# A change to a kernel

A Trainium2 kernel in raw Bass. Each change is traced through the code before it is run; then its result is given, and at the end why.

## The inputs

From the reference program:

~~~python
kernel_name = 'mk_adaln_d1_jaxref_r4_5d569c'
~~~

The reference program's inputs, by name, type and shape:

~~~text
L0_attn_x: float32 [4, 2048, 256]
L0_attn_head_dim_mask: int32 [128]
L0_attn_w_q: float32 [256, 128]
L0_attn_w_k: float32 [256, 128]
L0_attn_w_v: float32 [256, 128]
L0_attn_w_o: float32 [128, 256]
L0_ffn_shared_gate: float32 [512, 256]
L0_ffn_shared_up: float32 [512, 256]
L0_ffn_shared_down: float32 [256, 512]
L0_ffn_gate_w: float32 [8, 256, 512]
L0_ffn_up_w: float32 [8, 256, 512]
L0_ffn_down_w: float32 [8, 512, 256]
L0_ffn_router_w: float32 [8, 256]
L0_ffn_routing_bias: float32 [8]
L0_c: float32 [4, 256]
L0_wmod: float32 [256, 1536]
~~~

## The kernel

This version passes the check below. Parts that the changes do not touch are left out, as marked.

~~~python
from contextlib import ExitStack
from itertools import chain
import numpy as np
import concourse.bass as bass
from concourse import mybir
F32 = mybir.dt.float32
F32R = mybir.dt.float32r
BF16 = mybir.dt.bfloat16
I32 = mybir.dt.int32
U32 = mybir.dt.uint32
ALU = mybir.AluOpType
ACT = mybir.ActivationFunctionType
AX_X = mybir.AxisListType.X
P = 128
# ... lines 15 to 17 left out
def product(pe, out, l_hi, l_lo, r_hi, r_lo, first=True, last=True):
# ... lines 19 to 21 left out
def hold(eng, d, semaphore, value):
    eng.wait_ge(semaphore, value)
    eng.sem_inc(d.passed, 1)
def attention_phase(nc, d, x, cT_in, wmod, wqkv, wo, mask, router_w, router_bias):
    NB, S, H = x.shape
    D = P
    HC = H // P
    NT = S // P
    GQ = 256
    NG = S // GQ
    ALL = NB * NG
    SCALE = float(D) ** -0.5
    PAIR = 1024
    HALF = NT // 2
    RING = 3 * HALF
    QS = NG + 1
    with ExitStack() as ctx:
        sb = lambda n, s, t: ctx.enter_context(nc.sbuf_tensor(n, s, t))
        sem = lambda n: ctx.enter_context(nc.semaphore(n))
# ... lines 41 to 43 left out
        y_bank = ctx.enter_context(nc.psum_tensor("y_bank", [P, 512], F32))
        rows, ident = d.mod_rows, d.ident
        W = d.piece
        region = lambda n, s, t, o: nc.alloc_sbuf_tensor_at(n, s, t, offset=o)
        at = lambda k: d.z_at + 4 * S * k
# ... lines 49 to 52 left out
        at = lambda k: d.w_shared_at + 4 * k
# ... lines 54 to 66 left out
        piece_raw = sb("piece_raw", [P, W], F32)
# ... lines 68 to 70 left out
        assert nc.sbuf_base >= d.h0_at + 4 * (d.steps // len(d.groups) + 3) * d.row
        wo_hi = sb("wo_hi", [P, 2, H], F32R)
        assert nc.sbuf_base >= d.h0_at + 8 * (d.steps // len(d.groups)) * d.row
        XR = sb("XR", [P, 3, 2, H], F32)
# ... lines 75 to 81 left out
        wmod_rows = region("wmod_rows", [P, 2, HC, 512], F32, d.z_at + 4 * S * 5)
        wmod_sb = flat[:, 0:HC * 6 * H].rearrange("p (k n) -> p k n", k=HC)
# ... lines 84 to 89 stand in the diff
        negmax = sb("negmax", [P, 2], F32)
        esum = sb("esum", [P, 2, 2, 2], F32)
        den = sb("den", [P, 2, 2], F32)
        rden = sb("rden", [P, 2, 2], F32)
        pT_hi = sb("pT_hi", [P, RING, GQ], F32R)
        pT_lo = sb("pT_lo", [P, RING, GQ], F32R)
        early_hi = pT_hi[:, 0:NT, :].rearrange("p (m c) q -> p m c q", c=HC)
        early_lo = pT_lo[:, 0:NT, :].rearrange("p (m c) q -> p m c q", c=HC)
        assert nc.sbuf_base <= d.xT_at
        qT_hi = sb("qT_hi", [P, QS, GQ], F32R)
# ... lines 100 to 105 stand in the diff
        x_in = [sem(f"x_in{i}") for i in range(3)]
        xr_in = [sem(f"xr_in{i}") for i in range(3)]
# ... lines 108 to 121 left out
        y_mm, x1_done = sem("y_mm"), sem("x1_done")
# ... lines 123 to 152 left out
        def store(sp, G):
# ... lines 154 to 156 left out
            if G + 3 < ALL:
                sp.wait_ge(d.stats1_done, 2 * G + 2)
# ... lines 159 to 164 left out
        def _(sp):
# ... lines 166 to 169 left out
                sp.dma_start(XS[:, m % 3], x_v[m // NG, :, t:t + 2, :]).then_inc(x_in[m % 3], 16)
            def load_piece(i):
# ... lines 172 to 179 stand in the diff
            chunk(0)
            chunk(1)
# ... lines 182 to 186 left out
            sp.dma_start(d.mod_d.rearrange("o (b k n) -> (o b) k n", b=NB, k=2), row_buf).then_inc(rows_moved, 16)
            sp.wait_ge(rows_moved, 16)
            sp.dma_start(rows[:, :, :],
                         d.mod_d.rearrange("o (b n) -> o b n", b=NB)[:, :, 0:3 * H].to_broadcast([P, NB, 3 * H])
# ... lines 191 to 197 left out
            for G in range(ALL):
# ... lines 199 to 212 left out
                if G == NG * (NB - 1) + 5:
# ... lines 214 to 216 left out
                    sp.dma_start(d.w_shared[:].bitcast(F32), d.w_parts[0].rearrange("p a n -> p (a n)")
                                 ).then_inc(d.shared_ready, 16)
# ... lines 219 to 222 left out
        def _(pool):
            d.set_constants(pool)
            def reciprocal_deviation(m):
                pool.wait_ge(stats_done, 4 * m + 4)
                pool.tensor_scalar(veps[:, m % 3, :], mv[:, m % 3, :, 1], EPS, None, ALU.add).then_inc(rstd_done, 1)
# ... lines 228 to 230 left out
            def normalise(m):
                pool.wait_ge(rstd_done, 2 * m + 2)
                for t in range(2):
                    pool.tensor_scalar(XS[:, m % 3, t, :], XS[:, m % 3, t, :], mv[:, m % 3, t, 0:1],
                                       rstd[:, m % 3, t:t + 1], ALU.subtract, ALU.mult).then_inc(xhat_done, 1)
# ... lines 236 to 240 left out
            def bounded(gate, n):
                pool.tensor_scalar(sign[:], gate, 0.0, 2.0, ALU.is_ge, ALU.mult).then_inc(row_fix, 1)
# ... lines 243 to 245 left out
                pool.tensor_tensor(gate, gate, sign[:], ALU.mult).then_inc(row_fix, 1)
                pool.wait_ge(row_fix, n + 3)
                pool.tensor_scalar(gate, gate, FLOOR, None, ALU.max).then_inc(row_fix, 1)
                pool.wait_ge(row_fix, n + 4)
                pool.tensor_tensor(gate, gate, sign[:], ALU.mult).then_inc(row_fix, 1)
                pool.wait_ge(row_fix, n + 5)
            def output_weights(b):
                if b >= 2:
                    pool.wait_ge(y_mm, NG * (b - 1))
                pool.tensor_tensor(wo_gated[:], wo_masked[:], rows[:, b, 0:H], ALU.mult).then_inc(wo_split, 1)
# ... lines 256 to 269 left out
            pool.tensor_scalar(row_buf[:, 1, 0:H], row_buf[:, 1, 0:H], 1.0, None, ALU.add).then_inc(row_fix, 1)
# ... lines 271 to 273 left out
            pool.wait_ge(rows_moved, 32)
# ... lines 275 to 283 stand in the diff
                if m > NG + 1:
# ... lines 285 to 418 left out
        def _(pe):
# ... lines 420 to 535 left out
            def project(G):
# ... lines 537 to 546 left out
                mm.then_inc(y_mm, 1)
# ... lines 548 to 589 left out
        def _(dve):
# ... lines 591 to 597 left out
            def normalise(m):
                dve.wait_ge(rstd_done, 2 * m + 2)
                for t in range(2):
                    dve.tensor_scalar(XS[:, m % 3, t, :], XS[:, m % 3, t, :], mv[:, m % 3, t, 0:1],
                                      rstd[:, m % 3, t:t + 1], ALU.subtract, ALU.mult).then_inc(xhat_done, 1)
# ... lines 603 to 611 left out
            def values_queries_low(m):
# ... lines 613 to 617 left out
                dve.scalar_tensor_tensor(out=lo, in0=vq_home(m)[:, GQ:2 * GQ], scalar=SCALE, in1=hi.bitcast(F32),
                                         op0=ALU.mult, op1=ALU.subtract).then_inc(vq_lo_done, 1)
            def queries_low(m):
                dve.wait_ge(vq_hi_done, 2 * m + 1)
                hi, lo = q_of(m)
                dve.scalar_tensor_tensor(out=lo, in0=vq_home(m)[:, GQ:2 * GQ], scalar=SCALE, in1=hi.bitcast(F32),
                                         op0=ALU.mult, op1=ALU.subtract).then_inc(vq_lo_done, 1)
# ... lines 625 to 631 left out
            dve.tensor_scalar(ce[:], ce[:], 1.0, None, ALU.add).then_inc(silu_c, 1)
# ... lines 633 to 635 left out
            dve.tensor_tensor(cT[:], cT[:], ce[:], ALU.mult).then_inc(silu_c, 1)
# ... lines 637 to 641 left out
            dve.tensor_scalar(mod_cols[:, 1], cols[:, 1], 1.0, None, ALU.add).then_inc(mod_fix, 1)
# ... lines 643 to 653 left out
            dve.tensor_scalar(wo_masked[:], wo_raw, mask_f[:], None, ALU.mult).then_inc(w_split, 1)
# ... lines 655 to 681 left out
            def denominators(G):
                dve.wait_ge(exp_done, 4 * G + 4)
                dve.tensor_reduce(den[:, G % 2, :], esum[:, G % 2, :, :], AX_X, ALU.add).then_inc(den_done, 1)
# ... lines 685 to 689 left out
            def residual(G):
                dve.wait_ge(y_mm, G + 1)
                dve.wait_ge(den_done, 2 * G + 2)
                dve.wait_ge(xr_in[G % 3], 16 * (G // 3 + 1))
                for c in range(2):
                    tile = XR[:, G % 3, c, :]
                    dve.scalar_tensor_tensor(out=tile, in0=y_bank[:, H * c:H * c + H],
                                             scalar=rden[:, G % 2, c:c + 1], in1=tile,
                                             op0=ALU.mult, op1=ALU.add).then_inc(x1_done, 1)
            def residual_statistics(G):
                for c in range(2):
                    dve.wait_ge(x1_done, 2 * G + c + 1)
                    dve.bn_stats(d.stats1[:, 2 * G + c, :], XR[:, G % 3, c, :]).then_inc(d.stats1_done, 1)
# ... lines 703 to 706 left out
            for G in range(ALL):
# ... lines 708 to 717 left out
                for b in range(NB - 1):
                    if G == NG * (b + 1) + 2:
                        dve.wait_ge(d.stats1_done, 2 * NG * (b + 1))
# ... lines 721 to 767 left out
def gated_blocks(ctx, nc, d, tag, count, H, I):
    HC, IC = H // P, I // P
    HALF_IC = IC // 2
    f = Namespace()
    sb = lambda n, s, t: ctx.enter_context(nc.sbuf_tensor(f"{tag}_{n}", s, t))
    sem = lambda n: ctx.enter_context(nc.semaphore(f"{tag}_{n}"))
    f.bank = [ctx.enter_context(nc.psum_tensor(f"{tag}_bank{i}", [P, 512], F32)) for i in range(8)]
    g_bank, u_bank, a_bank, x_bank = f.bank[0:4]
    f.y_bank = f.bank[4:6]
# ... lines 777 to 785 left out
    f.gate_mm, f.up_mm, f.silu_done, f.prod_done = sem("gate_mm"), sem("up_mm"), sem("silu_done"), sem("prod_done")
    f.aT_mm, f.aT_hi_done, f.aT_lo_done = sem("aT_mm"), sem("aT_hi_done"), sem("aT_lo_done")
    f.y_mm, f.y_out = sem("y_mm"), sem("y_out")
    of_two = x_bank[:, 0:2 * HC * P].rearrange("p (c t n) -> p c t n", c=HC, t=2)
# ... lines 790 to 795 left out
    def up_home(k):
        return (u_bank, a_bank)[k % 2]
    def pe_turn_rows(pe, m, columns, rows, ready, value, free=None, taken=0):
        pe.wait_ge(ready, value)
# ... lines 800 to 806 left out
    def pe_turn_two(pe, m, rows, ready, value):
        pe.wait_ge(ready, value)
# ... lines 809 to 814 left out
    def pe_pair_gate_up(pe, m, k, weights, up_free, value, beside=iter(())):
# ... lines 816 to 819 left out
        for out, hi, lo, done in ((g_bank, *weights[0], f.gate_mm), (up_home(k), *weights[1], f.up_mm)):
            if done is f.up_mm and inside(value - 1, count):
                pe.wait_ge(up_free, value)
# ... lines 823 to 835 left out
    def pe_pair_down(pe, t, homes, weights, parts=(0, 1)):
        hi, lo = weights[2]
        for half in parts:
            a_hi, a_lo = aT_home(homes[half])
            for i in range(HALF_IC):
                c = HALF_IC * half + i
                o = 2 * P * i + P * t
                mm = product(pe, f.y_bank[t][:, 0:H], a_hi[:, o:o + P], a_lo[:, o:o + P],
                             hi(c), lo(c), c == 0, c == IC - 1)
        if parts[-1] == 1:
            mm.then_inc(f.y_mm, 1)
    def act_both_high(act, m, k):
        both_high(act, d, x_bank, m, k)
    def act_two_high(act, m, slot):
        act.wait_ge(f.xT_mm, m + 2)
        act.activation(two_rows(xT_hi, slot), of_two, ACT.Copy).then_inc(f.xT_hi_done, 2)
    def act_pair_products_high(act, m, at):
        act.wait_ge(f.prod_done, m + 1)
        act.activation(aT_home(at)[0], prod[:], ACT.Copy).then_inc(f.aT_hi_done, 1)
# ... lines 855 to 867 left out
    def dve_products(dve, m, up):
        dve.wait_ge(f.silu_done, m + 1)
        dve.wait_ge(f.up_mm, m + 1)
        if inside(m - 1, count):
            dve.wait_ge(f.aT_lo_done, m)
        dve.tensor_tensor(prod[:], silu_g[:], up[:, 0:I], ALU.mult).then_inc(f.prod_done, 1)
    f.pair_rows, f.up_home = pair_rows, up_home
    f.pe_turn_rows, f.pe_turn_two = pe_turn_rows, pe_turn_two
    f.pe_pair_gate_up, f.pe_pair_down = pe_pair_gate_up, pe_pair_down
    f.act_both_high, f.act_two_high, f.act_silu = act_both_high, act_two_high, act_silu
    f.act_pair_products_high = act_pair_products_high
    f.dve_both_low, f.dve_two_low, f.dve_products = dve_both_low, dve_two_low, dve_products
# ... lines 880 to 884 left out
    H = d.row - 4
    b = m // d.TB
    return d.mod_rows[:, b:b + d.NB // 2 + 1:d.NB // 2, k * H:k * H + H]
def both_rows(t, k):
    first = k // 2 % 2
    return t[:, first:3:2 - first, :, k % 2, :]
def normalise_rows(act, d, m):
    for part in range(2):
        n = m + d.steps * part
        act.activation(rows_at(d, m)[:, part, :], d.Z[:, d.home(n), :], ACT.Identity, scale=d.rstd[:, n:n + 1],
                       bias=d.offset[:, n:n + 1]).then_inc(d.norm_done, 1)
def scale_rows(dve, d, m):
    dve.wait_ge(d.norm_done, 2 * m + 2)
    dve.tensor_tensor(rows_at(d, m), rows_at(d, m), both_halves(d, m, 2), ALU.mult).then_inc(d.scaled_done, 1)
def shift_rows(dve, d, m):
    dve.wait_ge(d.scaled_done, m + 1)
    dve.tensor_tensor(rows_at(d, m), rows_at(d, m), both_halves(d, m, 1), ALU.add).then_inc(d.rows_ready, 1)
def turn_rows_of(pe, d, bank, m):
    HC = (d.row - 4) // P
# ... lines 904 to 916 left out
def join_statistics(dve, d, b):
# ... lines 918 to 922 left out
    dve.tensor_tensor(both, mean(0), mean(1), ALU.add).then_inc(d.moments, 1)
    dve.tensor_tensor(squares, second(0), second(1), ALU.add).then_inc(d.moments, 1)
    dve.wait_ge(d.moments, 5 * b + 3)
    dve.scalar_tensor_tensor(out=gap, in0=gap, scalar=(d.row - 4) / 4.0, in1=gap,
                             op0=ALU.mult, op1=ALU.mult).then_inc(d.moments, 1)
    dve.wait_ge(d.moments, 5 * b + 4)
    dve.tensor_tensor(squares, squares, gap, ALU.add).then_inc(d.moments, 1)
# ... lines 930 to 936 left out
def offsets(dve, d, first, last):
    tb = slice(d.TB * first, d.TB * last + d.TB)
    dve.wait_ge(d.rstd_done, 2 * last + 2)
    dve.scalar_tensor_tensor(out=d.offset[:, tb], in0=d.mean_sum[:, tb], scalar=-0.5, in1=d.rstd[:, tb],
                             op0=ALU.mult, op1=ALU.mult).then_inc(d.offset_done, 1)
# ... lines 942 to 945 left out
def columns_of(parts, lo_at, o, n):
    return lambda c: parts[:, o + n * c:o + n * c + n], lambda c: parts[:, lo_at + o + n * c:lo_at + o + n * c + n]
def ffn_phase(nc, d, out):
    E, I, W, ROW = d.E, d.I, d.piece, d.row
    H = ROW - 4
    HC, IC = H // P, I // P
    NB, NT, TB = d.NB, d.NT, d.TB
    T = P * NT
    STEPS = d.steps
    ALL = STEPS + d.extra
    B = d.blocks
    NP = d.pairs
    L0 = ALL + 2 * NP
    LATE = NT - ALL
    GROUPS = len(d.groups)
    GS = STEPS // GROUPS
    RING = d.ring
# ... lines 963 to 984 stand in the diff
    with ExitStack() as ctx:
        sb = lambda n, s, t: ctx.enter_context(nc.sbuf_tensor(n, s, t))
        sem = lambda n: ctx.enter_context(nc.semaphore(n))
        f = gated_blocks(ctx, nc, d, "f", L0 + LATE, H, I)
# ... lines 989 to 992 left out
        spare = d.spare
        SLOT = 2 * GS * ROW
        in_slot = lambda ap: ap.rearrange("p (s t h) -> p s t h", s=2, t=GS)
# ... lines 996 to 1005 stand in the diff
        late_norm = of_two(more[:, o:o + 2 * H])
        assert o + 2 * H <= SLOT
        h = more[:, SLOT:SLOT + 4 * ROW].rearrange("p (s t h) -> p s t h", s=2, t=2)
        o = SLOT + 4 * ROW
        y, late_vt = (of_two(more[:, o + 2 * H * k:o + 2 * H * k + 2 * H]) for k in range(2))
        assert o + 4 * H <= 2 * SLOT
        rstd, offset = d.rstd, d.offset
# ... lines 1013 to 1016 left out
        slots = d.w_all[:, 0, 0:SLOTS * C * H].bitcast(F32).rearrange("p (r t h) -> p r t h", r=SLOTS, t=C)
        three = lambda n, t=F32: sb(n, [P, GS, 2, E], t)
# ... lines 1019 to 1022 left out
        slot = rest
# ... lines 1024 to 1033 left out
        PLAN_GROUP = GROUPS - 4
        behind = h_rows[PLAN_GROUP % RING].rearrange("p s t h -> p (s t h)")[:, 0:B * E].rearrange(
# ... lines 1036 to 1041 left out
        free_i = sb("free_i", [1, E], I32)
        x_loaded, gate_loaded = d.x_loaded, sem("s_gate_loaded")
# ... lines 1044 to 1050 stand in the diff
        sent = [sem(f"sent{i}") for i in range(RING)]
        free_known, padded, plan = sem("free_known"), sem("padded"), sem("plan")
# ... lines 1053 to 1055 left out
        y_in = [sem(f"y_in{i}") for i in range(SLOTS)]
        y_sum = [sem(f"y_sum{i}") for i in range(SLOTS)]
        gated_done, out_done, stored = sem("gated"), sem("out_done"), sem("stored")
# ... lines 1059 to 1061 left out
        ROUTE = SCORED + 6
        PLAN = 20 + E - 1
# ... lines 1064 to 1069 stand in the diff
        def at(j):
            return slice(j, j + 1) if isinstance(j, int) else ds(j, 1)
# ... lines 1072 to 1079 left out
        def experts(eng, j):
            at_pack = at(j // 2 if isinstance(j, int) else half(j, 0))
# ... lines 1082 to 1090 left out
        def home(m):
            return m % 3 if m < ALL else (0, 3, 1, 2)[(m - ALL) % 4]
        def step_of(s):
            return STEPS + s if s < d.extra else L0 + s - d.extra
        def single_norm(s):
            return early_norm[:, s % 2, :] if s < d.extra else late_norm[:, s % 2, :]
        def single_vt(s):
            return early_vt[:, s % 2, :] if s < d.extra else late_vt[:, s % 2, :]
        def shared_count(m):
# ... lines 1100 to 1105 stand in the diff
                         .to_broadcast([P, NB, H])).then_inc(gate_loaded, 16)
            for j in range(2):
                for k in range(HC):
                    src = d.mod_d.rearrange("o (b j c p) -> p (o j) c b", b=NB, j=4, c=HC)[:, j + 1, k, :]
                    sp.dma_start(d.mod_cols[:, j, k, :], src, allow_slow_non_contiguous=True).then_inc(gate_loaded, 16)
            for semaphore, value in d.x1_stored:
                sp.wait_ge(semaphore, value)
# ... lines 1113 to 1116 left out
            sp.dma_start(d.x_rows[d.spare_row:d.spare_row + 2 * P * E, :].rearrange("(e p) h -> p e h", p=P),
                         d.pad[:].unsqueeze(1).to_broadcast([P, 2 * E, ROW])).then_inc(padded, 16)
# ... lines 1119 to 1128 stand in the diff
                sp.dma_start(d.x_rows[ds(row, 2 * P), :].rearrange("(e p) h -> p e h", p=P),
                             d.pad[:].unsqueeze(1).to_broadcast([P, 2, ROW])).then_inc(padded, 16)
            for b in range(NB):
                sp.wait_ge(x_loaded[b], 16)
# ... lines 1133 to 1140 stand in the diff
                    end = sp.value_load(d.ends_i[0:1, e - 2:e - 1], min_val=0, max_val=2 * NP)
                    hold(sp, d, f.y_mm, end + ALL)
                for k in range(PIECES):
# ... lines 1144 to 1168 stand in the diff
        def _(pool):
            d.set_tables(pool)
            deviations(pool, d, NB - 1)
            for g, (first, size) in enumerate(d.groups):
                pool.wait_ge(rows_ready, first + size)
                pool.wait_ge(placed, 2 * g + 2)
                for i in range(size):
                    for part in range(2):
                        n = STEPS * part + first + i
                        for k in range(2):
                            pool.indirect_dma_start(
                                d.x_rows, bass.IndirectOffsetOnAxis(ap=place_i[:, k, n:n + 1], axis=0),
                                h_rows[g % RING][:, part, i, :], None).then_inc(sent[g % RING], 16)
            pool.wait_ge(padded, 16 * (E + 1))
            pool.wait_ge(plan, PLAN)
            for i in range(RING):
                pool.wait_ge(sent[i], ONCE * (GROUPS // RING))
# ... lines 1186 to 1203 left out
            load(0, 0)
            load(1, 1)
# ... lines 1206 to 1212 stand in the diff
        @block.scalar
        def _(act):
            def normalise(m):
                if m % TB == 0:
                    act.wait_ge(offset_done, m // TB + 1)
                    for k in (m // TB, m // TB + NB // 2):
                        act.wait_ge(x_loaded[k], 16)
                g = m // GS
                if m % GS == 0 and g >= RING:
                    act.wait_ge(sent[g % RING], ONCE * (g // RING))
                normalise_rows(act, d, m)
            def normalise_single(s):
                if s >= 2:
                    act.wait_ge(f.xT_mm, step_of(s - 2) + 1)
                n = STEPS + s
                act.activation(single_norm(s), Z[:, d.home(n), :], ACT.Identity, scale=rstd[:, n:n + 1],
                               bias=offset[:, n:n + 1]).then_inc(single_done, 1)
            def single_high(s):
                m = step_of(s)
                b = (STEPS + s) // TB
                act.wait_ge(f.xT_mm, m + 1)
                if s == 0:
                    act.wait_ge(gate_loaded, 80)
# ... lines 1236 to 1242 left out
                act.activation(f.pair_rows(f.xT_hi, m), single_vt(s).rearrange("p (c t) -> p c t", t=P),
                               ACT.Copy).then_inc(f.xT_hi_done, 1)
# ... lines 1245 to 1250 stand in the diff
                    act.wait_ge(d.w_ready, 16 * PIECES * e + 64)
                act.activation(of_half(d.w_cur_hi, n), raw_half(e, n), ACT.Copy).then_inc(w_hi_done, 1)
            for n in range(ALL):
                if n + 3 < STEPS:
                    normalise(n + 3)
                elif n + 3 < ALL:
                    normalise_single(n + 3 - STEPS)
                if n >= 1:
                    f.act_pair_products_high(act, n - 1, home(n - 1))
# ... lines 1260 to 1262 left out
                elif n + 2 < ALL:
# ... lines 1264 to 1277 left out
            def output(j, par, t):
                act.wait_ge(f.y_mm, 2 * j + (ALL + t + 1))
# ... lines 1280 to 1326 left out
        def _(pe):
# ... lines 1328 to 1374 left out
            def down_two(j, par, e):
# ... lines 1376 to 1378 left out
                for t in range(2):
                    if inside(j - 1, NP):
                        pe.wait_ge(y_copied, 2 * j + (t - 1))
                    else:
                        pe.wait_ge(f.y_out, ALL - 1 + t)
                    f.pe_pair_down(pe, t, (home(k), home(k + 1)), (None, None, (columns(2 * W), columns(3 * W))))
            def bank_free(m):
                if m >= L0 and m - 2 < L0:
# ... lines 1387 to 1397 stand in the diff
                if 0 < n < ALL - 2:
                    turn(n + 2)
                elif n + 1 == ALL:
# ... lines 1401 to 1403 left out
                if n % GS == 1 and 1 <= n // GS <= GROUPS:
                    ranks(n // GS - 1)
# ... lines 1406 to 1408 left out
                f.pe_pair_gate_up(pe, n, n, shared_weights, f.prod_done, n - 1,
                                  chain(router(n), [lambda: turn(2)] if n == 0 else []) if routed else iter(()))
# ... lines 1411 to 1416 left out
            def step(j, par):
                if par == 0:
                    who[:] = experts(pe, j)
                last = isinstance(j, int) and j == NP - 1
# ... lines 1421 to 1434 left out
            for i in range(LATE):
                m = L0 + i
                if i + 2 < LATE:
# ... lines 1438 to 1440 left out
                elif i % 2:
                    down_pair(m - 3)
                f.pe_pair_gate_up(pe, m, m, shared_weights, f.prod_done, m - 1)
            last = L0 + LATE - 2
            for k in range(2):
                pe.wait_ge(f.aT_lo_done, last + k + 1)
# ... lines 1447 to 1453 stand in the diff
                scale_rows(dve, d, m)
# ... lines 1455 to 1461 left out
            def add_logits(n):
                dve.wait_ge(logit_turned, n // 2 + 1)
# ... lines 1464 to 1479 stand in the diff
                return h_rows[g % RING][:, :, :, H + j].rearrange("p s t -> p t s")
            three_d = lambda v: v[:, :, :, :].rearrange("p t s e -> p (t s) e")
            two_d = lambda v: v[:, :, :].rearrange("p t s -> p (t s)")
            wide = lambda v: two_d(v).unsqueeze(2).to_broadcast([P, 2 * GS, E])
            codes = d.codes[:].unsqueeze(1).to_broadcast([P, 2 * GS, E])
# ... lines 1485 to 1508 left out
            def scores(g):
                first, size = d.groups[g]
# ... lines 1511 to 1517 left out
            def place(g):
                first, size = d.groups[g]
# ... lines 1520 to 1524 left out
                for k, (pick, to) in enumerate(((pick1, riding(g, 1)), (pick2, place2[:]))):
                    routed(dve.tensor_tensor(three_d(coded), three_d(slot), three_d(pick), ALU.mult))
                    routed(dve.tensor_reduce(to, coded[:], AX_X, ALU.add))
                    dve.tensor_copy(in_group(place_i[:, k, :], first, size), to).then_inc(placed, 1)
# ... lines 1529 to 1541 left out
            def plan_counts():
                dve.wait_ge(sent[PLAN_GROUP % RING], ONCE * (PLAN_GROUP // RING + 1))
# ... lines 1544 to 1586 left out
            def tell(j, par):
# ... lines 1588 to 1590 left out
                rows_of = d.block_rows[:, at(j), :].rearrange("p o t -> p (o t)")
                dve.tensor_tensor(is_first[:, par, :], ride[:, par, :, 1], rows_of, ALU.is_equal).then_inc(told, 1)
                dve.wait_ge(told, 4 * j + 1)
                dve.scalar_tensor_tensor(out=goes_to[:, par, :], in0=is_first[:, par, :], scalar=-float(T),
                                         in1=ride[:, par, :, 0], op0=ALU.mult, op1=ALU.add).then_inc(told, 1)
                dve.tensor_tensor(score[:, par, :], is_first[:, par, :], ride[:, par, :, 3], ALU.mult).then_inc(told, 1)
                dve.wait_ge(told, 4 * j + 3)
                dve.tensor_tensor(score[:, par, :], score[:, par, :], ride[:, par, :, 2], ALU.add).then_inc(told, 1)
            def split_low(j, n, e):
                dve.wait_ge(w_hi_done, 2 * j + n + 1)
# ... lines 1601 to 1625 stand in the diff
            d.last_statistics()
            dve.wait_ge(d.stats1_done, NT)
            join_statistics(dve, d, NB - 1)
            for n in range(ALL):
                if n == 2:
# ... lines 1631 to 1638 stand in the diff
                    shared_out(n - 3)
                if n >= 1:
                    f.dve_pair_products_low(dve, n - 1, home(n - 1))
                if n + 2 < STEPS:
                    f.dve_both_low(dve, n + 2, n + 2)
                elif n + 2 < ALL:
                    single_low(n + 2 - STEPS)
                elif n + 1 == ALL:
# ... lines 1647 to 1649 left out
                if n == STEPS + 1:
                    dve.tensor_copy(free_i[:], base[0:1, GROUPS, :]).then_inc(free_known, 1)
# ... lines 1652 to 1669 left out
            def step(j, par):
                if par == 0:
                    who[:] = experts(dve, j)
                first = isinstance(j, int) and j == 0
# ... lines 1674 to 1680 stand in the diff
                    split_low(j, 1, who[1 + par])
                if inside(j + 1, NP):
# ... lines 1683 to 1685 left out
                f.dve_pair_products_low(dve, m, home(k))
# ... lines 1687 to 1690 left out
                tell(j, par)
                if inside(j + 1, NP):
# ... lines 1693 to 1726 stand in the diff
    d.minus_half = sb("minus_half", [P, 16], F32)
    d.before = sb("before", [P, P], BF16)
# ... lines 1729 to 1753 left out
        H = d.row - 4
# ... lines 1755 to 1768 left out
def layer(nc, x, mask, cT_in, wmod, wqkv, wo, shared_gate, shared_up, shared_down, router_w, router_bias,
          gate_w, up_w, down_w, out):
    d = Namespace()
    NB, S, H = x.shape
    E = router_w.shape[2]
    T = NB * S
    TOP = 2
    d.NB, d.NT, d.E = NB, T // P, E
# ... lines 1777 to 1782 left out
    I = shared_gate.shape[2]
    d.piece = H * I // P
    d.row = H + 4
    d.TB = S // P
# ... lines 1787 to 1791 left out
    d.groups = [(n, chunk) for n in range(0, d.steps, chunk)]
    d.x1 = nc.dram_tensor("x1", (T, H), F32, kind="Internal").ap()
# ... lines 1794 to 1802 stand in the diff
        sb = lambda n, s, t: ctx.enter_context(nc.sbuf_tensor(n, s, t))
        sem = lambda n: ctx.enter_context(nc.semaphore(n))
        d.mod_rows = sb("mod_rows", [P, NB, 3 * H], F32)
        d.stats1 = sb("stats1", [P, T // P, 6], F32)
        d.mean_gap, d.mean_sum, d.squares, d.rstd, d.offset = (
# ... lines 1808 to 1810 left out
        d.stats1_done = sem("stats1_done")
# ... lines 1812 to 1814 left out
        d.shared_ready = sem("shared_ready")
# ... lines 1816 to 1826 left out
        d.w_shared = nc.alloc_sbuf_tensor_at("w_shared", [P, 6 * d.piece], F32R, offset=d.w_shared_at)
        d.first_half = (0, NB // 2)
        batches = [b + NB // 2 * k for b in range(NB // 2) for k in range(2)]
        d.home = lambda n: d.TB * batches.index(n // d.TB) + n % d.TB
# ... lines 1831 to 1836 left out
        d.GS = d.steps // len(d.groups)
        slot = 2 * d.GS * d.row
        d.h0_at = base + 16 * d.piece
        d.xT_at = base + 87040
        h0 = nc.alloc_sbuf_tensor_at("h0_rows", [P, slot], F32, offset=d.h0_at)
        d.h_rows = [h0[:, 0:slot].rearrange("p (s t h) -> p s t h", s=2, t=d.GS)]
        d.xT_hi, d.xT_lo = (nc.alloc_sbuf_tensor_at(n, [P, 3, H // P, 2, P], F32R, offset=d.xT_at + 24 * H * k)
                            for k, n in enumerate(("xT_hi", "xT_lo")))
        d.norm_done, d.scaled_done, d.rows_ready = sem("norm_done"), sem("scaled_done"), sem("rows_ready")
        d.xT_mm, d.xT_hi_done, d.xT_lo_done = sem("xT_mm"), sem("xT_hi_done"), sem("xT_lo_done")
        attention_phase(nc, d, x, cT_in, wmod, wqkv, wo, mask, router_w, router_bias)
        W = d.piece
        sb("w_block", [P, 12 * W], F32)
        at = nc.sbuf_base - 48 * W
        assert at == base
# ... lines 1852 to 1857 stand in the diff
        d.more_at = nc.sbuf_base - 8 * slot
        d.consts.numbers = sb("numbers", [P, d.blocks], F32)
        d.consts.own_rows = sb("own_rows", [P, d.pairs, 2], F32)
        d.tokens = sb("tokens", [P, d.NT], F32)
# ... lines 1862 to 1865 left out
        d.I = I
        ffn_phase(nc, d, out.rearrange("b (p t) h -> b p t h", p=P))
def kernel(**inputs):
# ... lines 1869 to 1872 left out
    H = a["wmod"].shape[0]
    E, _, I = a["ffn_gate_w"].shape
# ... lines 1875 to 1901 left out
~~~

## The check

Each version is built for the chip and then run in the instruction-level simulator with its race detector on. The run must end, and the outputs must be finite and agree with the reference within bounds. A version can fail by a data race, a semaphore race, a deadlock, NaN or inf, wrong values, a read of memory that it has not written, or a refusal by the build. The simulator fills memory that was never written with NaN and refuses most reads of bytes that still belong to an earlier tile. The race detector takes semaphore waits and drains, with what follows from them, as order. Queue order serves between TensorE's matmuls and transposes, except in the row-tile case below; on another engine it does not order a compute instruction's write after an earlier compute instruction's read, whatever the distance. It also counts as data races, when nothing orders them, two engines on one PSUM bank and 32-partition quadrant, reads included; two matmuls from different row tiles of one tiling mode into one bank and quadrant; and two Pool instructions in which different Q7 cores both read or both write the same 16 partitions, the cores being counted from each operand's start partition. A wait on an engine's compute instruction covers its earlier compute instructions. Most reads of SBUF or PSUM bytes last written under another tensor's name are refused, padding included.

## Change 1, to the kernel above

~~~diff
--- before.py
+++ after.py
@@ -84,6 +84,7 @@
         w_raw = flat[:, HC * 6 * H:HC * (6 * H + 3 * D)].rearrange("p (k n) -> p k n", k=HC)
         wo_raw = flat[:, HC * (6 * H + 3 * D):HC * (6 * H + 3 * D) + H]
         row_buf = XR[0:NB, :, :, :].rearrange("p a t h -> p (a t h)")[:, 0:4 * H].rearrange("p (k n) -> p k n", k=2)
+        gate_row = sb("gate_row", [P, H], F32)
         oT_hi = sb("oT_hi", [P, GQ], F32R)
         oT_lo = sb("oT_lo", [P, GQ], F32R)
         bmax = sb("bmax", [P, 2, 3], F32)
@@ -100,6 +101,13 @@
         qT_lo = sb("qT_lo", [P, QS, GQ], F32R)
         assert nc.sbuf_base >= d.xT_at + 48 * H
         PIECES = len(d.matrices)
+        FIRST_GATED = 2
+        def of_gated(i):
+            return FIRST_GATED <= i < FIRST_GATED + NB
+        def loads_up_to(i):
+            return 16 * sum(2 if of_gated(k) else 1 for k in range(i + 1))
+        def splits_up_to(i):
+            return sum(3 if of_gated(k) else 2 for k in range(i + 1))
         piece_in, piece_split, piece_out = sem("piece_in"), sem("piece_split"), sem("piece_out")
         c_loaded, cols_loaded, rows_loaded = sem("c_loaded"), sem("cols_loaded"), sem("rows_loaded")
         w_loaded, wo_loaded = sem("w_loaded"), sem("wo_loaded")
@@ -172,8 +180,11 @@
                 if i:
                     sp.wait_ge(piece_out, 32 * i)
                 sp.dma_start(piece_raw[:], d.matrices[i]).then_inc(piece_in, 16)
+                if of_gated(i):
+                    gate = d.mod_d.rearrange("o (b n) -> o b n", b=NB)[:, i - FIRST_GATED, 3 * H:4 * H]
+                    sp.dma_start(gate_row[:], gate.to_broadcast([P, H])).then_inc(piece_in, 16)
             def store_piece(i):
-                sp.wait_ge(piece_split, 2 * i + 2)
+                sp.wait_ge(piece_split, splits_up_to(i))
                 o = W * (i % 3)
                 for part, src in enumerate((piece_hi[:].bitcast(F32), piece_raw[:])):
                     sp.dma_start(d.w_parts[i // 3, :, part, o:o + W], src).then_inc(piece_out, 16)
@@ -275,9 +286,14 @@
             pool.wait_ge(w_split, 4)
             output_weights(0)
             def split_piece(i):
-                pool.wait_ge(piece_in, 16 * i + 16)
+                pool.wait_ge(piece_in, loads_up_to(i))
+                if of_gated(i):
+                    by_chunk = piece_raw[:].rearrange("p (c h) -> p c h", h=H)
+                    pool.tensor_tensor(by_chunk, by_chunk, gate_row[:].unsqueeze(1).to_broadcast([P, W // H, H]),
+                                       ALU.mult).then_inc(piece_split, 1)
+                    pool.wait_ge(piece_split, splits_up_to(i) - 2)
                 pool.tensor_copy(piece_hi[:], piece_raw[:]).then_inc(piece_split, 1)
-                pool.wait_ge(piece_split, 2 * i + 1)
+                pool.wait_ge(piece_split, splits_up_to(i) - 1)
                 pool.tensor_tensor(piece_raw[:].bitcast(F32R), piece_raw[:], piece_hi[:].bitcast(F32),
                                    ALU.subtract).then_inc(piece_split, 1)
             for m in range(NG + 1, ALL):
@@ -963,22 +979,12 @@
     C = 2
     CHUNKS = NT // C
     SLOTS = 8
-    FIRST = 4
-    chunk_order, chunks_of = [], []
-    resting = iter(range((ALL + FIRST) // C))
+    chunks_of, k = [], 0
     for i in range(LATE):
-        chunks_of.append([])
-        goal = len(chunk_order) + (0 if i < 4 else 1 if i % 2 and i > 9 else 2)
-        if i >= FIRST + 4 and i % 2 == 0:
-            chunks_of[i].append((ALL + i - 4) // C)
-        while len(chunk_order) + len(chunks_of[i]) < goal:
-            chunks_of[i].append(next(resting))
-        first = len(chunk_order)
-        chunk_order += chunks_of[i]
-        chunks_of[i] = list(range(first, len(chunk_order)))
-    assert len(chunk_order) == CHUNKS - 2
-    chunk_order += [CHUNKS - 1, CHUNKS - 2]
-    assert sorted(chunk_order) == list(range(CHUNKS))
+        n = 0 if i < 4 else 1 if i % 2 and 9 < i < LATE - 3 else 2
+        chunks_of.append(range(k, k + n))
+        k += n
+    assert k == CHUNKS
     PIECE = I
     PIECES = 4 * W // PIECE
     Z, rows = d.Z, d.mod_rows
@@ -996,10 +1002,9 @@
         of_two = lambda ap: ap.rearrange("p (a n) -> p a n", a=2)
         more, more_at = d.more, d.more_at
         h_rows = d.h_rows = [d.h_rows[0]] + [in_slot(part[:, o:o + SLOT])
-                                             for part, o in ((spare, 4 * W), (more, 0), (more, SLOT))]
-        early_norm, early_vt, early_gys = (of_two(spare[:, SLOT + 2 * H * k:SLOT + 2 * H * k + 2 * H]) for k in range(3))
-        assert SLOT + 6 * H <= 4 * W
-        gys = [early_gys, of_two(more[:, 0:2 * H])]
+                                             for part, o in ((spare, SLOT + 4 * H), (more, 0), (more, SLOT))]
+        early_norm, early_vt = (of_two(spare[:, SLOT + 2 * H * k:SLOT + 2 * H * k + 2 * H]) for k in range(2))
+        assert 2 * SLOT + 4 * H + 2 * W <= 8 * W
         f.fourth = [nc.alloc_sbuf_tensor_at(n, [P, I], F32R, offset=more_at + 4 * (2 * H + I * k))
                     for k, n in enumerate(("aT_hi3", "aT_lo3"))]
         o = 2 * H + 2 * I
@@ -1044,7 +1049,6 @@
         router_split, offset_done = d.router_split, d.offset_done
         norm_done, scaled_done, rows_ready = d.norm_done, d.scaled_done, d.rows_ready
         single_done, vt_done = sem("single_done"), sem("f_vt_done")
-        gy_done = sem("gy_done")
         logit_mm, logit_copied, logit_turned = sem("logit_mm"), sem("logit_copied"), sem("logit_turned")
         logit_done, prob_done = sem("logit_done"), sem("prob_done")
         route, rank_mm, placed = sem("route"), sem("rank_mm"), sem("placed")
@@ -1064,6 +1068,7 @@
         ONCE = 16 * 2 * 2 * GS
         LOG_E = E.bit_length() - 1
         shared_weights = [columns_of(d.w_shared, 3 * W, W * k, n) for k, n in enumerate((I, I, H))]
+        other_down = columns_of(d.w_down, W, 0, H)
         y_v = d.y_rows[0:2 * T, :].rearrange("(k p t) h -> k p t h", k=2, p=P)
         half = lambda j, par: j // 2 if isinstance(j, int) else (j - par) // 2
         SPLIT_AT = STEPS + 7
@@ -1100,6 +1105,8 @@
             return m + 1 if m < ALL else ALL + m - L0 + 1
         def tile_of(m):
             return m if m < ALL else m - 2 * NP
+        def batch_of(m):
+            return tile_of(m) // TB
         @block.sync
         def _(sp):
             sp.dma_start(rows[:, :, 0:H], d.mod_d.rearrange("o (b n) -> o b n", b=NB)[:, :, 3 * H:4 * H]
@@ -1119,10 +1126,22 @@
             def load_weights(e, k, n):
                 o = n * k
                 part, at_w = (o // W) % 2, o % W
-                src = d.raw[e][part] if o < 2 * W else d.w_parts[(3 + e) // 3, :, part, W * ((3 + e) % 3):W * ((3 + e) % 3) + W]
+                i = d.first_down + e
+                src = d.raw[e][part] if o < 2 * W else d.w_parts[i // 3, :, part, W * (i % 3):W * (i % 3) + W]
                 sp.dma_start(d.w_all[:, e % 2, o:o + n].bitcast(F32), src[:, at_w:at_w + n]).then_inc(d.w_ready, 16)
+            def load_down(b):
+                i = 2 + b
+                if b % 2:
+                    to = d.w_down[:].rearrange("p (a n) -> p a n", a=2)
+                else:
+                    to = d.w_shared[:].rearrange("p (a n) -> p a n", a=2)[:, :, 2 * W:3 * W]
+                sp.dma_start(to.bitcast(F32), d.w_parts[i // 3, :, :, W * (i % 3):W * (i % 3) + W]
+                             ).then_inc(d.shared_ready, 16)
             for k in range(4):
                 load_weights(0, k, W)
+            load_down(1)
+            sp.wait_ge(f.y_mm, TB)
+            load_down(2)
             sp.wait_ge(free_known, 1)
             for e in range(E):
                 row = sp.value_load(free_i[0:1, e:e + 1], min_val=0, max_val=d.all_rows - 2 * P)
@@ -1133,8 +1152,9 @@
             sp.wait_ge(gate_loaded, 80)
             sp.wait_ge(plan, PLAN)
             sp.wait_ge(f.xT_mm, ALL)
-            sp.wait_ge(gy_done, ALL)
-            sp.wait_ge(sent[0], ONCE * (GROUPS // RING))
+            sp.wait_ge(f.y_out, ALL)
+            for i in range(2):
+                sp.wait_ge(sent[i], ONCE * (GROUPS // RING))
             sp.wait_ge(d.w_ready, 64)
             for e in range(1, E):
                 if e >= 2:
@@ -1144,25 +1164,27 @@
                     load_weights(e, k, PIECE)
                     sp.wait_ge(d.w_ready, 16 * (PIECES * (e - 1) + k + 1) + 64)
             def load(k):
-                n = C * chunk_order[k]
+                n = C * k
                 sp.dma_start(slots[:, k % SLOTS], y_v[0, :, n:n + C, :]).then_inc(y_in[k % SLOTS], 16)
+            sp.wait_ge(f.up_mm, L0)
+            load_down(3)
             sp.wait_ge(f.y_mm, L0)
             for t in range(2):
                 sp.wait_ge(y_sent[t], 16 * NP)
             for k in range(SLOTS):
                 load(k)
-            for k in range(CHUNKS):
-                if k == CHUNKS - 2:
-                    continue
+            for k in range(CHUNKS - 1):
+                n = C * k
                 sp.wait_ge(out_done, k + 1)
-                n = C * chunk_order[k]
+                sp.wait_ge(f.y_out, max(ALL, n + C))
                 sp.dma_start(out[n // TB, :, n % TB:n % TB + C, :], Z[:, d.home(n):d.home(n) + C, :]
                              ).then_inc(stored, 16)
                 if k + SLOTS < CHUNKS:
                     load(k + SLOTS)
-            n = C * chunk_order[CHUNKS - 2]
+            n = C * (CHUNKS - 1)
+            sp.wait_ge(out_done, CHUNKS)
             for t in range(C):
-                sp.wait_ge(gy_done, ALL + FIRST + t + 1)
+                sp.wait_ge(f.y_out, n + t + 1)
                 sp.dma_start(out[n // TB, :, n % TB + t, :], Z[:, d.home(n + t), :]).then_inc(stored, 16)
             sp.wait_ge(stored, 16 * (CHUNKS - 1 + C))
         @block.gpsimd
@@ -1206,7 +1228,7 @@
             pairs(pool, step)
             scatter(NP - 1, (NP - 1) % 2)
             for k in range(CHUNKS):
-                n = C * chunk_order[k]
+                n = C * k
                 pool.wait_ge(y_in[k % SLOTS], 16 * (k // SLOTS + 1))
                 pool.dma_start(slots[:, k % SLOTS], y_v[1, :, n:n + C, :], accum_op=ALU.add
                                ).then_inc(y_sum[k % SLOTS], 16)
@@ -1245,6 +1267,7 @@
             def split_high(j, n, e):
                 if isinstance(e, int):
                     act.wait_ge(sent[1], ONCE * (GROUPS // RING))
+                    act.wait_ge(f.y_mm, 2 * TB)
                     act.wait_ge(d.w_ready, 64)
                 else:
                     act.wait_ge(f.up_mm, 2 * j + (ALL + n - 1))
@@ -1387,11 +1410,15 @@
                     pe.wait_ge(y_copied, m - ALL - 1)
                 elif m >= 2:
                     pe.wait_ge(f.y_out, shared_count(m - 2))
+            def shared_of(m):
+                return shared_weights[0:2] + [other_down if batch_of(m) % 2 else shared_weights[2]]
             def down_pair(m):
                 pe.wait_ge(f.aT_lo_done, m + 2)
+                if tile_of(m) % TB == 0:
+                    pe.wait_ge(d.shared_ready, 16 * batch_of(m) + 16)
                 for t in range(2):
                     bank_free(m + t)
-                    f.pe_pair_down(pe, t, (home(m), home(m + 1)), shared_weights)
+                    f.pe_pair_down(pe, t, (home(m), home(m + 1)), shared_of(m))
             pe.wait_ge(router_split, 2)
             pe.wait_ge(d.shared_ready, 16)
             for n in range(ALL):
@@ -1447,7 +1474,7 @@
                 for t in range(2):
                     if k == 0:
                         bank_free(last + t)
-                    f.pe_pair_down(pe, t, (home(last), home(last + 1)), shared_weights, (k,))
+                    f.pe_pair_down(pe, t, (home(last), home(last + 1)), shared_of(last), (k,))
         @block.vector
         def _(dve):
             def scale(m):
@@ -1464,16 +1491,14 @@
                 parts = l_bank[:, 0:8 * E].rearrange("p (q k e) -> p q e k", k=2, e=E)
                 pair = logits[:, n % GS:n % GS + 2, :, :].rearrange("p t s e -> p (t s) e")
                 dve.tensor_reduce(pair, parts, AX_X, ALU.add).then_inc(logit_done, 1)
-            def gated(m):
+            chunks_added = []
+            def shared_out(m):
                 dve.wait_ge(f.y_mm, m + 1)
-                if m == 0:
-                    dve.wait_ge(gate_loaded, 80)
-                dve.tensor_tensor(gys[m >= L0][:, m % 2, :], f.y_bank[m % 2][:, 0:H], rows[:, tile_of(m) // TB, 0:H],
-                                  ALU.mult).then_inc(f.y_out, 1)
-            def shared_out(m):
-                dve.wait_ge(f.y_out, shared_count(m))
+                k = tile_of(m) // C
+                if k in chunks_added:
+                    dve.wait_ge(out_done, k + 1)
                 z = Z[:, d.home(tile_of(m)), :]
-                dve.tensor_tensor(z, gys[m >= L0][:, m % 2, :], z, ALU.add).then_inc(gy_done, 1)
+                dve.tensor_tensor(z, f.y_bank[m % 2][:, 0:H], z, ALU.add).then_inc(f.y_out, 1)
             def in_group(t, first, size):
                 return t.rearrange("p (s t) -> p t s", s=2)[:, first:first + size]
             def riding(g, j):
@@ -1601,25 +1626,18 @@
                 dve.tensor_tensor(of_half(d.w_cur_lo, n), raw_half(e, n), of_half(d.w_cur_hi, n).bitcast(F32),
                                   ALU.subtract).then_inc(w_lo_done, 1)
             def gate_chunk(k):
+                if k == 0:
+                    dve.wait_ge(gate_loaded, 80)
                 dve.wait_ge(y_sum[k % SLOTS], 16 * (k // SLOTS + 1))
-                c = chunk_order[k]
-                if ALL + FIRST <= C * c < NT - C:
-                    dve.wait_ge(f.y_out, shared_count(L0 + C * c + C - 1 - ALL))
-                gate = rows[:, C * c // TB, 0:H].unsqueeze(1).to_broadcast([P, C, H])
+                gate = rows[:, C * k // TB, 0:H].unsqueeze(1).to_broadcast([P, C, H])
                 dve.tensor_tensor(slots[:, k % SLOTS], slots[:, k % SLOTS], gate, ALU.mult).then_inc(gated_done, 1)
-            def output_chunk(k):
-                n = C * chunk_order[k]
+            def output_chunk(k, tiles_added):
+                n = C * k
                 own = Z[:, d.home(n):d.home(n) + C, :]
-                dve.wait_ge(gy_done, min(ALL + FIRST, max(ALL, n + C)))
+                dve.wait_ge(f.y_out, min(tiles_added, n + C))
                 dve.wait_ge(gated_done, k + 1)
                 dve.tensor_tensor(own, own, slots[:, k % SLOTS], ALU.add).then_inc(out_done, 1)
-            def add_late(i):
-                k = chunk_order.index((ALL + i) // C)
-                m = L0 + i
-                dve.wait_ge(f.y_mm, m + 1)
-                dve.wait_ge(y_sum[k % SLOTS], 16 * (k // SLOTS + 1))
-                part = slots[:, k % SLOTS, (ALL + i) % C, :]
-                dve.tensor_tensor(part, f.y_bank[m % 2][:, 0:H], part, ALU.add).then_inc(f.y_out, 1)
+                chunks_added.append(k)
             dve.tensor_copy(base[:, 0, :], d.first_row[:, 0:E]).then_inc(d.base_set, 1)
             scale(2)
             shift(2)
@@ -1631,8 +1649,6 @@
                     offsets(dve, d, NB - 1, NB - 1)
                 if n + 3 < STEPS:
                     scale(n + 3)
-                if n >= 3:
-                    gated(n - 3)
                 if n + 3 < STEPS:
                     shift(n + 3)
                 if n >= 3:
@@ -1674,7 +1690,6 @@
                 (m, k), (m1, k1) = (place_of(j, par, n) for n in range(2))
                 f.dve_pair_products_low(dve, m - 1, home(ALL - 1) if first else home(k + 3))
                 if first:
-                    gated(ALL - 3)
                     shared_out(ALL - 3)
                 f.dve_products(dve, m, f.up_home(k))
                 if inside(j - 1, NP):
@@ -1693,34 +1708,25 @@
                     rides(j + 1, 1 - par)
                 if first:
                     for t in range(2):
-                        gated(ALL - 2 + t)
                         shared_out(ALL - 2 + t)
                 f.dve_products(dve, m1, f.up_home(k1))
             pairs(dve, step)
             for i in range(LATE):
                 m = L0 + i
-                if 3 <= i < 3 + FIRST:
-                    gated(m - 3)
+                if i >= 3:
                     shared_out(m - 3)
-                elif i >= 3:
-                    add_late(i - 3)
                 f.dve_pair_products_low(dve, m - 1, home(m - 1))
                 if i + 2 < LATE:
                     single_low(d.extra + i + 2)
-                f.dve_products(dve, m, f.up_home(m))
+                if i < LATE - 1:
+                    f.dve_products(dve, m, f.up_home(m))
                 for k in chunks_of[i]:
                     gate_chunk(k)
-                    output_chunk(k)
+                    output_chunk(k, ALL + max(0, i - 2))
             last = L0 + LATE - 1
-            gate_chunk(CHUNKS - 2)
-            output_chunk(CHUNKS - 2)
+            f.dve_products(dve, last, f.up_home(last))
             f.dve_pair_products_low(dve, last, home(last))
-            add_late(LATE - 3)
-            gate_chunk(CHUNKS - 1)
-            output_chunk(CHUNKS - 1)
-            for m in (last - 1, last):
-                gated(m)
-                dve.wait_ge(out_done, CHUNKS - 1)
+            for m in range(last - 2, last + 1):
                 shared_out(m)
 def constants(nc, d, sb, sem, E, NBLK):
     d.ident = sb("ident", [P, P], F32)
@@ -1794,9 +1800,10 @@
     d.x_rows = nc.dram_tensor("x_rows", (d.all_rows, d.row), F32, kind="Internal").ap()
     d.mod_d = nc.dram_tensor("mod_d", (1, NB * 4 * H), F32, kind="Internal").ap()
     d.y_rows = nc.dram_tensor("y_rows", (TOP * T + P, H), F32, kind="Internal").ap()
-    d.w_parts = nc.dram_tensor("w_parts", ((E + 5) // 3, P, 2, 3 * d.piece), F32, kind="Internal").ap()
+    d.first_down = 2 + NB
+    d.w_parts = nc.dram_tensor("w_parts", ((d.first_down + E + 2) // 3, P, 2, 3 * d.piece), F32, kind="Internal").ap()
     one_row = lambda a: a.rearrange("p a b -> p (a b)")
-    d.matrices = [one_row(a) for a in (shared_gate, shared_up, shared_down)]
+    d.matrices = [one_row(a) for a in (shared_gate, shared_up) + NB * (shared_down,)]
     d.matrices += [one_row(down_w[e]) for e in range(E)]
     d.raw = [[one_row(a[e]) for a in (gate_w, up_w)] for e in range(E)]
     with ExitStack() as ctx:
@@ -1852,6 +1859,7 @@
         d.w_all = nc.alloc_sbuf_tensor_at("w_all", [P, 2, 4 * W], F32R, offset=at)
         d.w_cur_hi, d.w_cur_lo = (nc.alloc_sbuf_tensor_at(n, [P, 2 * H // P, I], F32R, offset=at + 8 * W * k)
                                   for k, n in ((4, "w_cur_hi"), (5, "w_cur_lo")))
+        d.w_down = nc.alloc_sbuf_tensor_at("w_down", [P, 2 * W], F32R, offset=at + 16 * W + 4 * (2 * slot + 4 * H))
         d.spare = nc.alloc_sbuf_tensor_at("spare_rows", [P, 8 * W], F32, offset=at + 16 * W)
         d.mod_cols = sb("mod_cols1", [P, 2, H // P, NB], F32)
         d.more = sb("more_rows", [P, 2 * slot], F32)
~~~

### Trace

**Step 1. Hunks in order.**
- `gate_row` [P,H] is new SBUF in the attention phase.
- `FIRST_GATED`, `of_gated`, `loads_up_to` and `splits_up_to` give new counts for `piece_in` and `piece_split`.
- `load_piece` adds a gate DMA for pieces 2..NB+1, and `store_piece` takes the new count.
- Pool `split_piece` multiplies `piece_raw` by `gate_row`.
- The chunk schedule becomes sequential.
- `h_rows[1]` moves and `gys` goes. `gy_done` goes, and `other_down` and `batch_of` are new.
- sp gets `load_down(1..3)` on `d.shared_ready`, with changed waits.
- `split_high` waits `f.y_mm`, and `down_pair` waits `shared_ready` per batch.
- dve drops `gated` and `add_late`, and `shared_out` reads PSUM directly.
- `w_parts` and `matrices` grow, and `d.w_down` is a new region.

**Step 2. Sizes.** `load_down` covers b up to 3, so NB=4. `y_bank` [P,512] split in two gives H=256, and `d.row` is 260. The new `assert k == CHUNKS` must hold. With CHUNKS=32 and LATE=22, i=4..21 gives 36, less one for each of 11, 13, 15 and 17, which is 32. The old count for LATE=22 is 36−6=30=CHUNKS−2, which agrees. So ALL=42, STEPS=32, TB=16. The 8 slots of 512 fit in 4W with W=1024, I=512. GS=4 makes SLOT=2080.

**Step 3. Does the piece pipeline keep its counts?** `splits_up_to` runs 2, 4, 7, 10, 13, 16, 18. For i=2 the gate multiply makes 5, and `splits_up_to(i) - 2` is 5. The copy makes 6, matching `- 1`, and the subtract makes 7, which the store awaits. `loads_up_to(2)` is 64, i.e. 16+16+32. Both DMAs of a piece are awaited as a total, and the next load waits `piece_out, 32 * i`, which follows the Pool reads of `gate_row`. Those counts agree. The Pool multiply has SBUF operands only, and its view (c h) has W//H=4 chunks of H output columns, so gating by H is right.

**Step 4. Does the gate row exist when read?** `mod_d` is written under `rows_moved`, and sp waits 16 there. The call of `load_piece(2)` is left out, so its place cannot be read, though it belongs to the later G loop. The width 3H:4H is the slice loaded into `rows[:, :, 0:H]`.

**Step 5. Do the DRAM indices fit?** `first_down`=6. If E=8, there are 14 matrices and (6+8+2)//3=5 groups hold 15. Expert e is at 6+e, as `load_weights` computes. Batch b's matrix is 2+b, as `load_down` computes.

**Step 6. Memory overlays.** In `spare`, h0 takes 0..2080, early norm/vt 2080..3104, `h_rows[1]` 3104..5184, and `w_down` 5184..7232 of 8192. The `w_all[:,1]` part is 0..4096, `w_cur_hi` 4096..6144, `w_cur_lo` 6144..8192. So `w_down` lies under both `w_cur` tensors.
- Batch 1 is read by tiles 16..31, and `act.wait_ge(f.y_mm, 2 * TB)` holds the first `w_cur_hi` write until 32 tiles are done. `split_low` follows through `w_hi_done`.
- `h_rows[1]` now reaches `w_all[:,1]`, and sp waits `sent[0]` and `sent[1]`.
- `load_down(3)` waits `up_mm` ≥ L0, so every expert gate/up product, the reader of `w_cur`, has ended.
- `load_down(2)` waits `y_mm` ≥ 16, so all batch 0 reads of the down part of `w_shared` have ended.

The data overwrites are ordered. `gate_row` adds 1024 bytes before `assert nc.sbuf_base <= d.xT_at`; left-out allocations prevent forming that total.

**Step 7. Which increments can meet the `shared_ready` waits?** PE runs `pe.wait_ge(d.shared_ready, 16 * batch_of(m) + 16)` at tiles 0, 16, 32, 48: values 16, 32, 48, 64. The increments are the first `w_shared` load, then `load_down(1)`, `(2)`, `(3)`.

At tile 16 PE needs 32, meaning the first load and `load_down(1)`. On sp the lines are `load_down(1)`, `sp.wait_ge(f.y_mm, TB)`, `load_down(2)`. `y_mm` reaches 16 when `down_pair(14)` ends tile 15. The next down pair is `down_pair(16)`, whose wait for 32 comes after that increment. So `load_down(2)` may be issued before PE has passed the wait for 32.

Does anything show `load_down(1)` landed by then? sp has no wait on `shared_ready`, and y_mm=16 depends only on batch 0 weights. The DMA engines page of the Trainium skill says completion is not FIFO per issuing engine, and warns that two DMAs in flight sharing one semaphore can pass a wait before the earlier one has landed. So increments of `load_down(2)` can fill the 32 while `w_down` is unfinished. Nothing closes this.

**Step 8. The other values.** At 48, `load_down(3)` needs `up_mm` ≥ L0, which PE reaches long after tile 32's wait, so that pair is ordered. But 48 is the full sum of three loads, so it is sound. At 16, `load_down(1)` is issued in sp's preamble of the second phase; a printed wait by sp for the first `w_shared` load is absent, and left-out lines could hold one. The wait for 16 may have the same fault. By contrast the loads of experts 1 onward wait `d.w_ready` after every piece, and expert 0's four are awaited as a total of 64, so that semaphore never has this ambiguity.

**Step 9. dve accumulation.** `shared_out` waits `y_mm` m+1, reads PSUM as one operand and Z as the other, and increments `y_out`, which PE's `bank_free` awaits before reuse. Does a Z tile get two unordered additions? For chunk 21 (tiles 42, 43), at i=16 the additions precede it and `output_chunk` waits y_out ≥ 44. Chunk 31 at i=21 runs before tiles 62, 63: it waits min(61,64)=61, then `shared_out` waits out_done ≥ 32. Chunk 30 (tiles 60, 61) also precedes tile 61 and is caught by `chunks_added`. sp stores wait `y_out` n+C, and the last chunk goes tile by tile.

**Step 10. Deadlock?** `load(31)` on sp needs y_out 48, reached at i=8, while dve wants chunk 31 at i=21. `split_high` waits y_mm 32, and tile 31's product depends on no expert split. sp's wait for y_mm 16 precedes padding that no early tile needs. No cycle appears.

**Step 11. Forecast.** The certain ordering fault on the printed lines is step 7: the wait for 32 on `shared_ready` can be met by `load_down(2)` in place of `load_down(1)`. This should be met as a semaphore race, with the attention space assert and left-out waits as lesser doubts.

Verdict before the run: it fails with a semaphore race (chance of passing: 24 in 100).

### Result

The version failed with a data race.

~~~text
RaceCondition: Single-core race (core 0)
WRITE(spare_rows_9004) without proper synchronization with prior op READ(XR) that updates x1_out1 to 176, but this WRITE only waited on x1_out1 >= 160. The prior op is SDMA packets on HWDGE queue of SP (qSPDynamicHW) engines 0,1,2,3,4,5,6,7,8,9,10,11,12,13,14,15 (#148 on engine 0).
Prior Instruction I-379 :  SP DMACopy wait:S[x1_done]>=64 out=[dt.float32@x1_set+1576448:[[4096, 128], [1, 512]]] in=[dt.float32@XR_set+512:[[1536, 128], [1, 512]]] queue=qSPDynamicHW mode=Copy oob_is_err=True cce_op=AluOpType.bypass single_packet=False ant_dge_precooked=True  update:S[x1_out1]+=16
Current Instruction I-10297 : ACT Activation out=[dt.float32@spare_rows_9004_set+3104:[[8192, 128], [1, 256]]] in=[dt.float32@Z_49_set+1024:[[16384, 128], [1, 256]], dt.float32@offset1_set+4:[[64, 128], [1, 1]], dt.float32@rstd1_set+4:[[64, 128], [1, 1]], 0] func=ActivationFunctionType.Identity  update:S[norm_done]++1
~~~

## Trying a fix

I-10297 is ACT's normalise(4), writing `h_rows[1]` at `spare_rows` element 3104. I-379 is SP's x1 store for G=31, reading XR slot 31 % 3 = 1; only its completion brings `x1_out1` to 16·11 = 176. ACT's order covers 160. Moving `h_rows[1]` from `4 * W` = 4096 to `SLOT + 4 * H` = 3104 put it over XR. At m=0 ACT waits only for batches 0 and 2. It needs `x_loaded[NB - 1]`, whose load must follow the last stores, before m=GS; earlier groups use `h0`. DVE's final `bn_stats` reads the same slot, so `stats1_done` must reach NT too. Step 7's shared count is mended as well: SP waits 16 before `load_down(1)` and 32 before `load_down(2)`.

~~~diff
--- before.py
+++ after.py
@@ -1140,6 +1140,8 @@
             for k in range(4):
                 load_weights(0, k, W)
+            sp.wait_ge(d.shared_ready, 16)
             load_down(1)
             sp.wait_ge(f.y_mm, TB)
+            sp.wait_ge(d.shared_ready, 32)
             load_down(2)
             sp.wait_ge(free_known, 1)
@@ -1243,4 +1245,7 @@
                 if m % GS == 0 and g >= RING:
                     act.wait_ge(sent[g % RING], ONCE * (g // RING))
+                if m == GS:
+                    act.wait_ge(x_loaded[NB - 1], 16)
+                    act.wait_ge(d.stats1_done, NT)
                 normalise_rows(act, d, m)
             def normalise_single(s):
~~~

ACT's first write into the moved `h_rows[1]` then follows the last x1 stores and the last statistics, neither of which needs normalise(4), so no cycle appears. The two SP waits order each shared-weight load after the increments that PE counts. The left-out order of the batch 3 load is likely, not certain. The main risk is another overlap of the moved regions or a hidden chunk-order fault. Chance of passing: 70 in 100.

The patched version passed the check.

The pass confirms that ACT's order now covers the last XR stores; the patched version was not run on a chip. It cures the fault but orders more than the fault needs: group 1 also waits for batch 3's load, although only the last stores and statistics had to be over. That the load follows those stores, and that `d.last_statistics` makes the printed `bn_stats` read of `XR` for G=31, rest on left-out lines. The two SP waits cover `load_down(1)` and `load_down(2)` only; `load_down(3)` was already ordered after PE's wait for 48 by its wait for `up_mm`. The `stats1_done` and `shared_ready` waits were not tested alone.

## Why change 1 failed

The deciding rule, from the message: a compute instruction's write must be ordered, by a wait or a chain of waits, after the completion of an SP DMA's earlier read of the same bytes, here the x1 store's read of its source. The `x1_stored` waits stand in the sp block and give ACT no order of their own. In the earlier kernel the start at byte 16384 likely lay past `XR`, so no such wait was needed.

A chip would be exposed too. The skill's overview calls unsynchronised concurrent access to the same memory a real hazard, and `x1` could be stored with normalised values (not run).

The trace in hindsight. Step 6 went wrong. It compares `h_rows[1]` only with tenants of the second phase, and closes with "The data overwrites are ordered". That no attention tensor was still in use there was assumed.

The printed asserts pointed at it: before `XR` the code demands `nc.sbuf_base >= d.h0_at + 8 * (d.steps // len(d.groups)) * d.row`, which is 8320 bytes past `d.h0_at`, so that assert keeps only `h0` below `XR`. `XR` is 3·2·256·4 = 6144 bytes long, and a region starting at byte 12416 can fall inside it. `normalise` shows no wait on the last stores.

Step 7's second fault is likely real, though no run named it: nothing printed orders `load_down(1)`'s landing before `load_down(2)`'s increments. Those increments are ordered neither after PE's wait for 32 nor after the increments that it counted. In the patched version SP waits for 16 and then 32 between the loads, which also removes step 8's doubt about 16. The run met the data race first, so step 11 forecast the wrong kind of failure and ranked the attention space too low.

To carry over. When a change moves a buffer to lower addresses in a region reused between phases, list the earlier phase's tensors on the new bytes and find the wait, or the chain of waits, that orders the first new access after their last use, DMA stores included.
